# A change to a kernel

A Trainium2 kernel in raw Bass. Each change is traced through the code before it is run; then its result is given, and at the end why.

## The inputs

From the reference program:

~~~python
kernel_name = 'mk_sandwich_d1_jaxref_r8_5de0bf'
~~~

The reference program's inputs, by name, type and shape:

~~~text
L0_attn_x: float32 [4, 1024, 128]
L0_attn_ln_g: float32 [128]
L0_attn_ln_b: float32 [128]
L0_attn_wq: float32 [128, 1024]
L0_attn_bq: float32 [1024]
L0_attn_wk: float32 [128, 1024]
L0_attn_bk: float32 [1024]
L0_attn_wv: float32 [128, 1024]
L0_attn_bv: float32 [1024]
L0_attn_w0: float32 [1024, 128]
L0_attn_b0: float32 [128]
L0_ffn_router_w: float32 [8, 128]
L0_ffn_lora_down: float32 [8, 16, 128]
L0_ffn_lora_up: float32 [8, 128, 16]
~~~

## The kernel

This version passes the check below. Parts that the changes do not touch are left out, as marked.

~~~python
import concourse.bass as bass
from concourse import mybir
from contextlib import ExitStack
def sandwich_kernel(nc, x, ln_gb, w_pairs, qk_bias, bv, w0, b0, router_t, down_t, up_r, out, sums_dram):
    fp32, fp32r, bf16 = mybir.dt.float32, mybir.dt.float32r, mybir.dt.bfloat16
    ALU = mybir.AluOpType
    ACT = mybir.ActivationFunctionType
    AX = mybir.AxisListType
    P = 128
    T, E = x.shape
    B = 4
    S = T // B
    QB = S // P
    HD = w0.shape[0]
    D = 64
    PAIRS = HD // P
    N = B * PAIRS
    HALF = S // 2
    EXPERTS = router_t.shape[1]
    RANK = P // EXPERTS
    EPS = 1e-5
    SCALE = D ** -0.5
    MASKED = -1e30
    FAR, NEAR, ONE, LITTLE = -2.0 ** 120, -2.0 ** 33, 1.0, 2.0 ** -87
    THREE = [2.0 ** -100, 2.0 ** -50, 1.0]
    BEFORE_ALL, IS_FIRST, IS_SECOND = -2.0 ** 126, -2.0 ** 76, -2.0 ** 26
# ... lines 27 to 30 left out
    T_STEPS = [range(0, 3), range(3, 7), range(7, 10)]
    BLOCKS = [[(0, 512, 512, 0, False)], [(0, 0, 512, 0, True)], [(1, 512, 512, 0, False)],
# ... lines 33 to 35 left out
    BLOCK_STEPS = len(BLOCKS)
    S_STEPS = [(1, range(3, 6)), (1, range(6, 9)), (2, range(0, 3))]
# ... lines 38 to 43 stand in the diff
    SUMMED = [s for s in range(STEPS) if s not in FIRST]
    LAST_SUMS = [(N - 1, s) for s in (4, 5, 6, 8, 9)]
# ... lines 46 to 51 left out
    def fills(t, g):
        found = []
        c, i = divmod(t, PAIRS)
        after, before = 1 <= c < B, c < B - 1
# ... lines 56 to 73 left out
        if after and (i, g) == (6, 1):
            found.append((("mix", c - 1, 0), y))
# ... lines 76 to 83 stand in the diff
            filled[t, g] = dict(count)
            for use, bank in fills(t, g):
# ... lines 86 to 89 left out
    def place(user):
        SPOT[user] = len(SPOT) % 3
        BEFORE[user] = holder.get(SPOT[user])
        holder[SPOT[user]] = user
# ... lines 94 to 102 stand in the diff
            for s in blocks:
                for h in range(2 * (t + ahead < N)):
                    place(("S", t + ahead, s, h))
            for use, bank in fills(t, g):
                if bank == "sc":
# ... lines 108 to 114 stand in the diff
            return ctx.enter_context(nc.sbuf_tensor(name, shape, dt))
        def ps(name, shape, dt=fp32):
            return ctx.enter_context(nc.psum_tensor(name, shape, dt))
        def sem(name):
            return ctx.enter_context(nc.semaphore(name))
        ident = sb("ident", [P, P])
        ident_bf = sb("ident_bf", [P, P], bf16)
        which = sb("which", [P, P], bf16)
        keys_before = sb("keys_before", [P, P], bf16)
# ... lines 124 to 126 left out
        key_mask = sb("key_mask", [P, HALF], bf16)
# ... lines 128 to 132 left out
        router_sb = sb("router_sb", [P, EXPERTS])
        down_sb = sb("down_sb", [P, P])
# ... lines 135 to 141 stand in the diff
        w0_sb = sb("w0_sb", [P, PAIRS, E])
        wqk_high, wqk_low = (sb(f"wqk_{i}", [P, PAIRS, 2, P], fp32r) for i in ("high", "low"))
        wv_high, wv_low = (sb(f"wv_{i}", [P, PAIRS, P], fp32r) for i in ("high", "low"))
        x_high, x_low = (sb(f"x_{i}", [P, S], fp32r) for i in ("high", "low"))
        q_high, q_low, k_high, k_low = ([sb(f"{n}{i}", [P, S], fp32r) for i in range(3)]
                                        for n in ("q_high", "q_low", "k_high", "k_low"))
# ... lines 148 to 154 stand in the diff
        shift_t = sb("shift_t", [32, P], bf16)
        shift_row = [sb(f"shift_row{i}", [P, S], bf16) for i in range(2)]
# ... lines 157 to 166 left out
        x_a = sb("x_a", [P, QB, E])
        y_a = sb("y_a", [P, QB, E])
        z_a = x_a
        x_b = sb("x_b", [P, QB, E])
# ... lines 171 to 178 stand in the diff
        s_small, s_const, s_w_high, s_w_low = (sem(n) for n in ("s_small", "s_const", "s_w_high", "s_w_low"))
        s_w = [sem("s_w_first"), sem("s_w_rest")]
        s_x = [sem("s_x_first"), sem("s_x_second")]
        s_xa, s_xb, s_cols, s_zero = sem("s_xa"), sem("s_xb"), sem("s_cols"), sem("s_zero")
# ... lines 183 to 189 stand in the diff
        s_lm, s_ge, s_gate, s_dg, s_upg, s_f = (sem(n) for n in ("s_lm", "s_ge", "s_gate", "s_dg", "s_upg", "s_f"))
        s_tail_free = sem("s_tail_free")
        s_n3, s_res, s_out = sem("s_n3"), sem("s_res"), sem("s_out")
        s_last_add, s_last_sum, s_last_out, s_last_prev, s_last_r, s_last_u, s_last_turn, s_last_logit, s_last_down, s_last_up = (
            sem(n) for n in ("s_last_add", "s_last_sum", "s_last_out", "s_last_prev", "s_last_r", "s_last_u", "s_last_turn",
                             "s_last_logit", "s_last_down", "s_last_up"))
        s_last_inv, s_last_f, s_last_n3, s_last = sem("s_last_inv"), sem("s_last_f"), sem("s_last_n3"), sem("s_last")
        s_bvw, s_zeros = sem("s_bvw"), sem("s_zeros")
        s_fill = {bank: sem(f"s_fill_{bank}") for bank in ("sc", 0, 1)}
# ... lines 199 to 204 stand in the diff
            sem(n) for n in ("s_o", "s_sums", "s_inv", "s_inv_out", "s_inv_row", "s_norm"))
        added = [total[:, 0, (N - 1) % 2], total[:, 1, N % 2]]
# ... lines 207 to 213 stand in the diff
        def at(*use):
            bank, _ = USE[use]
            return sc[:, SPOT[use], :] if bank == "sc" else st[bank][:].rearrange("p h q -> p (h q)")
        def wait_filled(eng, *use):
            bank, index = USE[use]
            eng.wait_ge(s_fill[bank], index + 1)
        def wait_taken(eng, *use):
            bank, index = USE[use]
            eng.wait_ge(s_free[bank], index + 1)
        def root_count(norm, c):
            order = ROOTS
            for b in range(B):
                for _, _, n, ahead in ROOT_TIMES:
                    of = b + 1 if ahead else b - 1
                    if 0 <= of < B and (n > 1 or of > 0):
                        order += 1
# ... lines 230 to 236 stand in the diff
            return ring[:, ring_count(n, s) % RING]
        def ring_count(n, s):
            return n * len(SUMMED) + SUMMED.index(s)
        SUMS = sum(len(TILES[s]) for s in SUMMED)
        def sums_before(s):
# ... lines 242 to 247 stand in the diff
            def load_x(dst, c, done):
                sp.dma_start(dst[:], x[bass.ds(c * S, S), :].rearrange("(t p) e -> p t e", p=P)).then_inc(done, 16)
            def load_weights(first, count):
# ... lines 251 to 263 stand in the diff
                for g in range(4):
                    sp.dma_start(sums[:, g, :], sums_row[32 * g:32 * g + 1, :].rearrange("o (p i) -> o p i", i=4)
                                 ).then_inc(s_sums, 16)
            def spread_sums(n):
                sp.wait_ge(s_inv, n + 1)
# ... lines 269 to 279 left out
            for dst, src in ((ln_col[:], ln_gb), (bias_col[:], qk_bias.rearrange("a p n -> p a n"))):
                sp.dma_start(dst, src).then_inc(s_cols, 16)
            load_weights(0, 2)
            load_weights(2, 6)
            for dst, src in ((router_sb[:], router_t), (both_ways[:], down_t), (up_sb[:], up_r),
                             (b0_row[:], b0.to_broadcast([P, E])),
                             (w0_sb[:], w0.rearrange("(a p) e -> p a e", p=P))):
# ... lines 287 to 293 stand in the diff
                    gather_sums(t - 1)
                    spread_sums(t - 1)
                if i == 1 and c > 0:
                    if c > 1:
                        sp.wait_ge(s_res, c - 1)
                        sp.dma_start(out[(c - 2) * S:(c - 1) * S, :].rearrange("(t p) e -> p t e", p=P),
# ... lines 300 to 306 stand in the diff
                    load_x(x_a, min(c + 2, B - 1), s_xa)
                if t < N - 1:
                    move_shift(t + 1)
            sp.wait_ge(s_res, B - 1)
            sp.dma_start(out[(B - 2) * S:(B - 1) * S, :].rearrange("(t p) e -> p t e", p=P), res_b[:]).then_inc(s_out, 16)
# ... lines 312 to 317 left out
        def _(pool):
# ... lines 319 to 325 left out
            nc.gpsimd.affine_select(out=ident_bf[:], in_=ident_bf[:], compare_op=ALU.not_equal, fill=1.0, base=0,
                                    pattern=[[-1, P]], channel_multiplier=1).then_inc(s_const, 1)
            nc.gpsimd.memset(which[:], 0.0)
            nc.gpsimd.memset(keys_before[:], 0.0)
            nc.gpsimd.memset(pick[:], 0.0)
# ... lines 331 to 336 stand in the diff
            def pool_link(ins):
                pool_links[0] += 1
# ... lines 339 to 354 stand in the diff
                reach(pool, s_r, c - 1)
                nc.gpsimd.tensor_tensor(acc[c % 2][:], y_a[:], b0_row[:].unsqueeze(1).to_broadcast([P, QB, E]),
                                        ALU.add).then_inc(s_y, 1)
            def add_res(c):
                pool.wait_ge(s_n3, c + 1)
                nc.gpsimd.tensor_tensor(res_b[:], res_b[:], x_b[:], ALU.add).then_inc(s_res, 1)
# ... lines 361 to 374 left out
            def low_w(part, pairs):
                pool.wait_ge(s_w_high, part + 1)
                nc.gpsimd.tensor_tensor(wqk_low[:, pairs], wt[:, pairs, 0:2 * P].rearrange("p a (b c) -> p a b c", b=2),
                                        wqk_high[:, pairs].bitcast(fp32), ALU.subtract)
                nc.gpsimd.tensor_tensor(wv_low[:, pairs], wt[:, pairs, 2 * P:],
                                        wv_high[:, pairs].bitcast(fp32), ALU.subtract).then_inc(s_w_low, 1)
            def gate_constants():
                nc.gpsimd.affine_select(out=earlier[:], in_=earlier[:], compare_op=ALU.is_ge, fill=0.0, base=-1,
                                        pattern=[[1, EXPERTS], [-1, EXPERTS]], channel_multiplier=0)
                pool_link(nc.gpsimd.affine_select(out=own[:], in_=own[:], compare_op=ALU.is_ge, fill=0.0, base=0,
                                                  pattern=[[-RANK, EXPERTS]], channel_multiplier=1))
                nc.gpsimd.affine_select(out=own[:], in_=own[:], compare_op=ALU.is_ge, fill=0.0, base=RANK - 1,
# ... lines 387 to 394 stand in the diff
                                            base=0, pattern=[[-1, P]], channel_multiplier=2)
                    pool_link(nc.gpsimd.affine_select(out=keys_before[rows, :], in_=keys_before[rows, :],
                                                      compare_op=ALU.is_ge, fill=FAR, base=0, pattern=[[1, P]],
# ... lines 398 to 405 stand in the diff
                                                          pattern=[[-1, P]], channel_multiplier=3))
                    pool_link(nc.gpsimd.affine_select(out=pick_masked[rows, :], in_=pick_masked[rows, :],
                                                      compare_op=ALU.is_ge, fill=BEFORE_ALL, base=6, pattern=[[1, P]],
# ... lines 409 to 413 left out
                    nc.gpsimd.affine_select(out=pick_masked[rows, :], in_=pick_masked[rows, :], compare_op=ALU.is_gt, fill=1.0,
                                            base=-1, pattern=[[0, P]], channel_multiplier=1)
                    last = nc.gpsimd.affine_select(out=pick[rows, :], in_=pick[rows, :], compare_op=ALU.is_gt, fill=1.0,
                                                   base=-1, pattern=[[0, P]], channel_multiplier=1)
# ... lines 418 to 434 stand in the diff
                for g in range(3):
                    for slot, stretch, norm, ahead in ROOT_TIMES:
# ... lines 437 to 460 left out
        def _(pe):
            made = {}
            def need(semaphore, count):
                if count > made.get(semaphore, 0):
                    made[semaphore] = count
                    pe.wait_ge(semaphore, count)
# ... lines 467 to 480 left out
            def turn_four(src, a, bank):
                for j in range(4):
                    last = nc.tensor.transpose(bank[:, j * P:(j + 1) * P], src[:, 4 * a + j, :], ident[:])
                return last
            def project(weight, n, products=range(6)):
                b, p = divmod(n, PAIRS)
                if b:
                    need_taken("z", b, 0)
                need(s_w_low, 1 if p < 2 else 2)
                use = ("qk"[weight], n, 0)
                if products[0] == 0:
                    next_use(use)
                high, low = wqk_high[:, p, weight, :], wqk_low[:, p, weight, :]
                for c, part in (divmod(product, 3) for product in products):
                    if not b:
                        need(s_xlow, c + 1)
                    dst, tokens = at(*use)[:, c * HALF:(c + 1) * HALF], slice(c * HALF, (c + 1) * HALF)
                    last = nc.tensor.matmul(dst, low if part == 1 else high, (x_high if part else x_low)[:, tokens],
                                            start=(part == 0), stop=(part == 2))
                return last
            def project_v(n, part):
# ... lines 502 to 508 left out
                for a in range(4):
# ... lines 510 to 512 left out
                    nc.tensor.matmul(dst, x_high[:, tokens], low, start=False, stop=False)
                    last = nc.tensor.matmul(dst, x_high[:, tokens], high, start=False, stop=True)
# ... lines 515 to 524 stand in the diff
                by_products = masked_by_products(n, s)
                banks = [sc[:, SPOT["S", n, s, h], :] for h in range(2)]
                rows = [slice(h * D, (h + 1) * D) for h in range(2)]
                for i, k0, w, col, diagonal in BLOCKS[s]:
                    for h in range(2):
                        last = nc.tensor.matmul(banks[h][:, col:col + w], q_high[n % 3][rows[h], i * P:(i + 1) * P],
                                                k_high[n % 3][rows[h], k0:k0 + w], start=True,
                                                stop=not (diagonal and by_products))
                    for h in range(2 * (diagonal and by_products)):
                        last = nc.tensor.matmul(banks[h][:, col:col + P], which[rows[h], :], keys_before[rows[h], :],
                                                start=False, stop=True)
                last.then_inc(s_score, 1)
            def score_t(n, s):
# ... lines 538 to 545 stand in the diff
                rows = [slice(h * D, (h + 1) * D) for h in range(2)]
# ... lines 547 to 613 left out
            def out_before(a):
                need(s_norm, N - 1)
                need(s_exp, STEPS * N - 1)
                need(s_free[0], filled[N, 0][0])
                for t in range(4 * a, 4 * a + 4):
# ... lines 619 to 627 stand in the diff
                for t in range(QB):
                    last = nc.tensor.matmul(at("out", n, 0)[:, t * P:(t + 1) * P], o_norm[:, t * P:(t + 1) * P],
# ... lines 630 to 637 left out
            def fill(use, bank):
# ... lines 639 to 641 left out
                if kind in ("q", "k"):
                    last = project("qk".index(kind), n)
# ... lines 644 to 650 stand in the diff
                    last = project_out(n)
                elif kind == "c0":
# ... lines 653 to 677 left out
                last.then_inc(s_fill[bank], 1)
            def unread(count):
                for _ in range(count):
# ... lines 681 to 719 stand in the diff
                    blocks, tiles = iter(blocks), iter(T_STEPS[g])
                    for kind in ORDER[g] if t else FIRST_ORDER[g]:
                        s = next(blocks if kind == "S" else tiles)
# ... lines 723 to 756 left out
        def _(act):
            act.wait_ge(s_const, 1)
            nc.scalar.activation(inv_sums[:, 0, 0:1], ones[:, 0:1], ACT.Exp)
            lines = [0]
            def take_z(src, tokens):
                lines[0] += 1
                nc.scalar.activation(src, src, ACT.Identity, bias=ln_col[:, 1:2], scale=ln_col[:, 0:1]).then_inc(s_zt_out, 1)
# ... lines 764 to 773 stand in the diff
                if place == 6:
                    act.wait_ge(s_root, root_count(0, b))
                    act.wait_ge(s_y, b)
                    norm_apply(0, y_a, x_a, low)
# ... lines 778 to 787 stand in the diff
                    reach(act, s_out, 16 * b)
                    norm_apply(2, res_b, acc[b % 2], low)
                elif place == 9:
                    norm_apply(2, res_b, acc[b % 2], high).then_inc(s_r, 1)
                elif place == 14:
                    act.wait_ge(s_root, root_count(3, b))
# ... lines 794 to 801 left out
            def exponentials(n, s):
                w = in_width(s)
                act.wait_ge(s_st, STEPS * n + s + 1)
                if s in FIRST:
                    if n > 1:
# ... lines 807 to 824 stand in the diff
                last.then_inc(s_zero, 1)
            def take_o(n, half):
                act.wait_ge(s_pv, STEPS * n + LAST[half] + 1)
                reach(act, s_norm, n - 1)
                nc.scalar.copy(o_raw[n % 2][:, half * HALF:(half + 1) * HALF], po[:]).then_inc(s_o, 1)
# ... lines 830 to 839 left out
            def take(use, bank):
# ... lines 841 to 845 left out
                if kind in ("q", "k"):
                    dst, w = (q_high, 0) if kind == "q" else (k_high, 1)
                    reach(act, s_st, STEPS * (n - 2))
                    nc.scalar.activation(dst[n % 3][:], src, ACT.Identity,
                                         bias=bias_col[:, n % PAIRS, w:w + 1]).then_inc(s_high, 1)
                elif kind == "v":
                    reach(act, s_pv, STEPS * (2 * n - 2))
# ... lines 853 to 859 stand in the diff
                    nc.scalar.copy(sums_row[:], src).then_inc(s_free[bank], 1)
                elif kind == "z":
                    take_z(src, slice(0, S))
                elif kind == "u":
                    nc.scalar.copy(u_t[:], src).then_inc(s_free[bank], 1)
                    wait_taken(act, *use)
                    spread_first(u_t)
                elif kind == "mix":
# ... lines 868 to 881 stand in the diff
            act.wait_ge(s_xt, 1)
            take_z(st[0][:, 1, :], slice(HALF, S))
            def take_half(dst, weight, half):
                tokens = slice(half * HALF, (half + 1) * HALF)
# ... lines 886 to 901 stand in the diff
                for g in range(3):
# ... lines 903 to 949 left out
        def _(dve):
            links = [0]
            def link(ins):
                links[0] += 1
# ... lines 954 to 960 stand in the diff
                for t in tiles:
                    last = nc.vector.bn_aggr(m[:, t, 0:2], stats[norm][:, t, :])
# ... lines 963 to 973 stand in the diff
                    reach(dve, s_shift, n)
                for h in range(2):
                    bank = sc[:, SPOT["S", n, s, h], :]
                    if s == 6 and masked_by_products(n, s):
                        last = nc.vector.tensor_reduce(least[:, h, 5:15:9], bank.rearrange("p (a k) -> p a k", a=2), AX.X,
                                                       ALU.max, negate=True)
                        last.then_inc(s_max, 1)
                        continue
                    for i, k0, w, col, diagonal in BLOCKS[s]:
                        a = 2 * i + diagonal if i < 4 else i + 8
                        if diagonal and not masked_by_products(n, s):
                            last = nc.vector.tensor_tensor_reduce(bank[:, col:col + w], bank[:, col:col + w], key_mask[:, 0:w], -1.0, 3e38,
                                                                  ALU.add, ALU.min, least[:, h, a:a + 1])
                        else:
                            last = nc.vector.tensor_reduce(least[:, h, a:a + 1], bank[:, col:col + w], AX.X, ALU.max,
# ... lines 989 to 995 stand in the diff
            def take_logits(bank, free, count):
                nc.vector.tensor_copy(gate[:, 0, :], bank).then_inc(free, 1)
                dve.wait_ge(free, count)
# ... lines 999 to 1005 stand in the diff
                link(nc.vector.tensor_tensor(rank8[:, 0], others, mine, ALU.is_equal))
# ... lines 1007 to 1054 left out
            def high_w(pairs, count):
                dve.wait_ge(s_w[count], 16)
                nc.vector.tensor_copy(wqk_high[:, pairs], wt[:, pairs, 0:2 * P].rearrange("p a (b c) -> p a b c", b=2))
                nc.vector.tensor_copy(wv_high[:, pairs], wt[:, pairs, 2 * P:]).then_inc(s_w_high, 1)
            low, high = range(4), range(4, 8)
            nc.vector.memset(zeros[:], 0.0).then_inc(s_zeros, 1)
            dve.wait_ge(s_x[0], 16)
            norm_stats(0, x_a, low).then_inc(s_var, 1)
# ... lines 1063 to 1073 stand in the diff
                nc.vector.tensor_tensor(x_low[:, half], st[0][:, a, :], x_high[:, half].bitcast(fp32),
                                        ALU.subtract).then_inc(s_xlow, 1)
            def before_scores(b, place):
                if place == 2:
                    dve.wait_ge(s_xa, 16 * b)
# ... lines 1079 to 1089 stand in the diff
                    norm_stats(2, acc[b % 2], low)
                elif place == 5:
                    norm_stats(2, acc[b % 2], high).then_inc(s_var, 1)
# ... lines 1093 to 1105 left out
            def add_last(a):
# ... lines 1107 to 1119 left out
                else:
                    dve.wait_ge(s_exp, STEPS * n + 9)
                    first, eighth = total[:, 1, n % 2], tile_of(n, 8)
                    nc.vector.tensor_copy(spare[:, :, 384:HALF], first[:, :, 384:HALF])
                    link(add(spare[:, :, 0:384], first[:, :, 0:384], eighth[:, :, 0:384]))
# ... lines 1125 to 1139 stand in the diff
                    ahead, blocks = firsts(t, g)
                    for k, s in enumerate(blocks):
# ... lines 1142 to 1249 left out
~~~

## The check

Each version is built for the chip and then run in the instruction-level simulator with its race detector on. The run must end, and the outputs must be finite and agree with the reference within bounds. A version can fail by a data race, a semaphore race, a deadlock, NaN or inf, wrong values, a read of memory that it has not written, or a refusal by the build. The simulator fills memory that was never written with NaN and refuses most reads of bytes that still belong to an earlier tile. The race detector takes semaphore waits and drains, with what follows from them, as order. Queue order serves between TensorE's matmuls and transposes, except in the row-tile case below; on another engine it does not order a compute instruction's write after an earlier compute instruction's read, whatever the distance. It also counts as data races, when nothing orders them, two engines on one PSUM bank and 32-partition quadrant, reads included; two matmuls from different row tiles of one tiling mode into one bank and quadrant; and two Pool instructions in which different Q7 cores both read or both write the same 16 partitions, the cores being counted from each operand's start partition. A wait on an engine's compute instruction covers its earlier compute instructions. Most reads of SBUF or PSUM bytes last written under another tensor's name are refused, padding included.

## Change 1, to the kernel above

~~~diff
--- before.py
+++ after.py
@@ -38,6 +38,7 @@
     ORDER = ["STSTTS", "STTSTTS", "STSTTS"]
     FIRST_S_STEPS = [(1, range(1, 5)), (1, range(5, 9)), (2, range(0, 3))]
     FIRST_ORDER = ["TSTSTSS", "STSTTSTS", "STSTTS"]
+    EARLY_STEPS = 7
     RING = 5
     FIRST = [0, 7]
     LAST = [6, 9]
@@ -76,8 +77,8 @@
         if after and (i, g) == (6, 2):
             found.append((("up", c - 1, 0), y))
         return found
-    USE = {("q", 0, 0): (1, 0), ("k", 0, 0): (0, 0), ("q", 1, 0): (1, 1), ("k", 1, 0): (0, 1), ("m", 0, 0): ("sc", 0)}
-    count = {"sc": 1, 0: 2, 1: 2}
+    USE = {("q", 0, 0): (1, 0), ("k", 0, 0): (0, 0), ("q", 1, 0): (1, 1), ("k", 1, 0): (0, 1), ("m", 0, 0): ("sc", 0), ("m", 0, 1): ("sc", 1)}
+    count = {"sc": 2, 0: 2, 1: 2}
     filled = {}
     for t in range(N):
         for g in range(3):
@@ -94,9 +95,11 @@
     for s in range(BLOCK_STEPS):
         for h in range(2):
             place(("S", 0, s, h))
-    place(("m", 0, 0))
+        if s == EARLY_STEPS:
+            place(("m", 0, 0))
     for h in range(2):
         place(("S", 1, 0, h))
+    place(("m", 0, 1))
     for t in range(N):
         for g in range(3):
             ahead, blocks = firsts(t, g)
@@ -108,7 +111,7 @@
                     place(use)
     def halves(n, s, h):
         return 2 * (BLOCK_STEPS * n + s) + h + 1
-    ROOT_TIMES = [(1, 1, 0, 1), (2, 0, 2, 0), (3, 2, 1, 1), (4, 1, 3, 0), (7, 2, 4, 0)]
+    ROOT_TIMES = [(1, 1, 0, 1), (2, 0, 2, 0), (4, 1, 3, 0), (7, 2, 4, 0)]
     ctx = ExitStack()
     with ctx:
         def sb(name, shape, dt=fp32):
@@ -135,7 +138,7 @@
         up_sb = sb("up_sb", [P, E])
         up_gated = sb("up_gated", [P, E])
         both_ways = sb("both_ways", [P, E])
-        minus_half = sb("minus_half", [P, QB])
+        minus_half = sb("minus_half", [P, QB, 2])
         earlier = sb("earlier", [P, EXPERTS, EXPERTS])
         own = sb("own", [P, EXPERTS])
         bias_col = sb("bias_col", [P, PAIRS, 2])
@@ -148,7 +151,7 @@
         v_sb = [sb(f"v_sb{i}", [P, QB, 2 * P]) for i in range(2)]
         ring = sb("ring", [P, RING, 2, HALF])
         total = sb("total", [P, 2, 2, 2, HALF])
-        wt = ring[:].rearrange("p r h q -> p (r h q)")[:, 0:PAIRS * 3 * P].rearrange("p (a b) -> p a b", a=PAIRS)
+        wt = total[:].rearrange("p a b h q -> p (a b h q)")[:, 2 * HALF:][:, 0:PAIRS * 3 * P].rearrange("p (a b) -> p a b", a=PAIRS)
         bv_wide = total[:, 1, 1].rearrange("p h q -> p (h q)").rearrange("p (a b) -> p a b", b=P)
         least = sb("least", [P, 2, 2 * QB])
         shift = sb("shift", [P, 2, 2, QB], bf16)
@@ -171,8 +174,10 @@
         res_b = sb("res_b", [P, QB, E])
         u_b = sb("u_b", [P, QB, E])
         u_t = sb("u_t", [P, S])
-        stats = [sb(f"stats{i}", [P, QB, 6]) for i in range(5)]
-        moments = [sb(f"moments{i}", [P, QB, 4]) for i in range(5)]
+        z_head = u_b
+        stats = {i: sb(f"stats{i}", [P, QB, 6]) for i in (0, 2, 3, 4)}
+        moments = {i: sb(f"moments{i}", [P, QB, 4]) for i in (2, 3, 4)}
+        first_moments = sb("first_moments", [P, QB, 7])
         sc = ps("sc", [P, 3, HALF])
         st = [ps(f"st{i}", [P, 2, HALF]) for i in range(2)]
         po = ps("po", [P, HALF])
@@ -183,7 +188,6 @@
         s_link, s_pool_link, s_zt_out = sem("s_link"), sem("s_pool_link"), sem("s_zt_out")
         s_least = sem("s_least")
         s_var, s_root = sem("s_var"), sem("s_root")
-        s_ya0 = sem("s_ya0")
         s_ya, s_y, s_z0, s_z, s_zt = sem("s_ya"), sem("s_y"), sem("s_z0"), sem("s_z"), sem("s_zt")
         s_xt, s_xhigh, s_xlow = sem("s_xt"), sem("s_xhigh"), sem("s_xlow")
         s_r, s_x1, s_u, s_ut_out, s_first = sem("s_r"), sem("s_x1"), sem("s_u"), sem("s_ut_out"), sem("s_first")
@@ -199,6 +203,7 @@
         s_free = {bank: sem(f"s_free_{bank}") for bank in ("sc", 0, 1)}
         s_high = sem("s_high")
         s_half, s_later_keys = sem("s_half"), sem("s_later_keys")
+        s_shift_half, s_first_row = sem("s_shift_half"), sem("s_first_row")
         s_score, s_max, s_shift, s_shift_row = (sem(n) for n in ("s_score", "s_max", "s_shift", "s_shift_row"))
         s_st, s_exp, s_pv, s_add = sem("s_st"), sem("s_exp"), sem("s_pv"), sem("s_add")
         s_o, s_sums, s_inv, s_inv_out, s_inv_row, s_norm = (
@@ -207,7 +212,7 @@
         by_head = [[sc[:, 1, :], sc[:, 2, :]], [st[1][:, 0, :], st[1][:, 1, :]]]
         block = ctx.enter_context(nc.Block())
         SLOTS = range(N)
-        ROOTS = 4
+        ROOTS = 3
         def reach(eng, semaphore, count):
             if count > 0:
                 eng.wait_ge(semaphore, count)
@@ -230,7 +235,7 @@
                         if (n, of) == (norm, c):
                             return order
         def last_root(norm, a):
-            return ROOTS + 5 * (B - 1) + 1 + [(2, 0), (3, 0), (2, 1), (3, 1), (4, 0), (4, 1)].index((norm, a))
+            return ROOTS + 4 * (B - 1) + 1 + [(2, 0), (3, 0), (2, 1), (3, 1), (4, 0), (4, 1)].index((norm, a))
         def tile_of(n, s):
             if s in FIRST:
                 return total[:, FIRST.index(s), n % 2]
@@ -242,6 +247,15 @@
             return sum(len(TILES[k]) for k in SUMMED if k < s)
         def half_of(s):
             return TILES[s][0][0]
+        def move_first(eng, half, h):
+            for k in range(2):
+                row, i = h * D + k, h * 16 + k * 8 + 4 * half
+                eng.dma_start(shift_row[0][row:row + 1, half * HALF:(half + 1) * HALF], shift_t[i:i + 4, :]
+                              ).then_inc(s_first_row, 16)
+        def root_and_moved(norm, t):
+            if norm < 2:
+                return first_moments[:, t, 3 + norm:4 + norm], first_moments[:, t, 5 + norm:6 + norm]
+            return moments[norm][:, t, 2:3], moments[norm][:, t, 3:4]
         @block.sync
         def _(sp):
             flat = sums_dram.rearrange("h p i -> (h p i)").rearrange("(g q) -> g q", g=4)
@@ -251,13 +265,17 @@
                 sp.dma_start(wt[:, first:first + count, :],
                              w_pairs[first:first + count, :, :].rearrange("a p n -> p a n")).then_inc(s_w[first > 0], 16)
             def move_shift(n):
-                if n < 2:
+                if n == 1:
                     sp.wait_ge(s_zero, 1)
                 wait_taken(sp, "m", n, 0)
                 reach(sp, s_st, STEPS * (n - 1))
                 for h in range(2):
                     sp.dma_start(shift_row[n % 2][h * D:h * D + 2, :], shift_t[h * 16:h * 16 + 16, :]
                                  ).then_inc(s_shift_row, 16)
+            def first_rows(half):
+                sp.wait_ge(s_zero, 1)
+                wait_taken(sp, "m", 0, half)
+                move_first(sp, half, 0)
             def gather_sums(n):
                 wait_taken(sp, "sum", n, 0)
                 reach(sp, s_inv, n)
@@ -287,7 +305,8 @@
                 sp.dma_start(dst, src).then_inc(s_small, 16)
             sp.dma_start(bv_col[:], bv.rearrange("o (a p) -> p (o a)", p=P),
                          allow_slow_non_contiguous=True).then_inc(s_small, 16)
-            move_shift(0)
+            for half in range(2):
+                first_rows(half)
             for t in SLOTS:
                 c, i = divmod(t, PAIRS)
                 if t >= 1:
@@ -300,7 +319,7 @@
                                      res_b[:]).then_inc(s_out, 16)
                     load_x(x_b, c - 1, s_xb)
                 if t == 0:
-                    sp.wait_ge(s_xt, 1)
+                    sp.wait_ge(s_ya, 1)
                     load_x(x_a, 1, s_xa)
                 if i == 6 and c < B - 1:
                     wait_filled(sp, "z", c + 1, 0)
@@ -331,6 +350,7 @@
             nc.gpsimd.memset(which_of_three[:], 0.0)
             nc.gpsimd.memset(pick_masked[:], 0.0)
             nc.gpsimd.memset(key_mask[:], 0.0)
+            nc.gpsimd.memset(shift[:], 0.0)
             nc.gpsimd.memset(earlier[:], 1.0)
             nc.gpsimd.memset(own[:], 1.0).then_inc(s_const, 1)
             pool_links = [0]
@@ -339,16 +359,35 @@
                 ins.then_inc(s_pool_link, 1)
                 pool.wait_ge(s_pool_link, pool_links[0])
             def roots_of(norm, count, part=slice(0, QB)):
+                pool.wait_ge(s_var, count - 1)
+                if norm == 0:
+                    both_roots(part, slice(0, 2))
+                    return
                 mean, variance, root, moved = (moments[norm][:, part, a:a + 1].rearrange("p t o -> p (t o)") for a in range(4))
-                pool.wait_ge(s_var, count)
-                pool_link(nc.gpsimd.tensor_tensor(root, variance, minus_half[:, part], ALU.pow))
+                pool_link(nc.gpsimd.tensor_tensor(root, variance, minus_half[:, part, 0], ALU.pow))
                 nc.gpsimd.tensor_tensor(moved, mean, root, ALU.mult).then_inc(s_root, 1)
+            def both_roots(part, norms):
+                mean, variance, root, moved = (first_moments[:, part, a:b] for a, b in ((0, 1), (1, 3), (3, 5), (5, 7)))
+                pool_link(nc.gpsimd.tensor_tensor(root[:, :, norms], variance[:, :, norms], minus_half[:, part, norms], ALU.pow))
+                for a in range(norms.start, norms.stop):
+                    last = nc.gpsimd.tensor_tensor(moved[:, :, a], mean[:, :, 0], root[:, :, a], ALU.mult)
+                last.then_inc(s_root, 1)
             def shifts(n):
                 pool.wait_ge(s_least, n + 1)
-                if n:
-                    wait_filled(pool, "m", n - 1, 0)
+                wait_filled(pool, "m", n - 1, int(n == 1))
                 pool_link(nc.gpsimd.tensor_copy(shift[:, :, 0, :], least[:, :, QB:]))
                 nc.gpsimd.tensor_tensor(shift[:, :, 1, :], least[:, :, QB:], shift[:, :, 0, :], ALU.subtract).then_inc(s_shift, 1)
+            def first_shifts(half):
+                blocks = slice(4 * half, 4 * half + 4)
+                if half:
+                    pool.wait_ge(s_max, 2 * BLOCK_STEPS)
+                    wait_filled(pool, "m", 0, 0)
+                else:
+                    pool.wait_ge(s_least, 1)
+                part = least[:, :, QB + 4 * half:QB + 4 * half + 4]
+                pool_link(nc.gpsimd.tensor_copy(shift[:, :, 0, blocks], part))
+                last = nc.gpsimd.tensor_tensor(shift[:, :, 1, blocks], part, shift[:, :, 0, blocks], ALU.subtract)
+                last.then_inc(s_shift if half else s_shift_half, 1)
             def start_acc(c):
                 pool.wait_ge(s_ya, c + 1)
                 wait_taken(pool, "c0", 0, 0)
@@ -387,8 +426,6 @@
                                         pattern=[[RANK, EXPERTS]], channel_multiplier=-1).then_inc(s_const, 1)
             def halves_of_masks():
                 pool.wait_ge(s_const, 3)
-                nc.gpsimd.affine_select(out=key_mask[:, 0:P], in_=key_mask[:, 0:P], compare_op=ALU.is_ge, fill=MASKED, base=0,
-                                        pattern=[[1, P]], channel_multiplier=-1)
                 for h in range(2):
                     rows = slice(h * D, (h + 1) * D)
                     nc.gpsimd.affine_select(out=which[rows, :], in_=which[rows, :], compare_op=ALU.not_equal, fill=LITTLE,
@@ -398,8 +435,17 @@
                                                       channel_multiplier=-2))
                     nc.gpsimd.affine_select(out=which[rows, :], in_=which[rows, :], compare_op=ALU.not_equal, fill=ONE,
                                             base=1, pattern=[[-1, P]], channel_multiplier=2)
-                    nc.gpsimd.affine_select(out=keys_before[rows, :], in_=keys_before[rows, :], compare_op=ALU.not_equal,
-                                            fill=NEAR, base=0, pattern=[[-1, P]], channel_multiplier=2)
+                    last = nc.gpsimd.affine_select(out=keys_before[rows, :], in_=keys_before[rows, :], compare_op=ALU.not_equal,
+                                                   fill=NEAR, base=0, pattern=[[-1, P]], channel_multiplier=2)
+                    if h == 0:
+                        pool_link(last)
+                last.then_inc(s_const, 1)
+                pool.wait_ge(s_const, 4)
+            def masks_of_three():
+                nc.gpsimd.affine_select(out=key_mask[:, 0:P], in_=key_mask[:, 0:P], compare_op=ALU.is_ge, fill=MASKED, base=0,
+                                        pattern=[[1, P]], channel_multiplier=-1)
+                for h in range(2):
+                    rows = slice(h * D, (h + 1) * D)
                     for j, factor in enumerate(THREE):
                         pool_link(nc.gpsimd.affine_select(out=which_of_three[rows, :], in_=which_of_three[rows, :],
                                                           compare_op=ALU.not_equal, fill=factor, base=j - 6,
@@ -418,17 +464,22 @@
                     if h == 0:
                         pool_link(last)
                 last.then_inc(s_const, 1)
-                pool.wait_ge(s_const, 4)
-            for count, (norm, part) in enumerate(((0, slice(0, 4)), (0, slice(4, 8)), (1, slice(0, 4)), (1, slice(4, 8)))):
-                roots_of(norm, count + 1, part)
-                if count == 1:
-                    low_w(0, slice(0, 2))
+                pool.wait_ge(s_const, 5)
+            pool.wait_ge(s_const, 3)
+            for a in range(2):
+                pool.wait_ge(s_var, a + 1)
+                both_roots(slice(4 * a, 4 * a + 4), slice(1, 2))
+            low_w(0, slice(0, 2))
             halves_of_masks()
+            both_roots(slice(0, QB), slice(0, 1))
+            masks_of_three()
+            gate_constants()
+            for half in range(2):
+                first_shifts(half)
             low_w(1, slice(2, 8))
-            gate_constants()
+            pool.wait_ge(s_w_low, 2)
             pool.wait_ge(s_small, 16 * 6)
             nc.gpsimd.tensor_copy(bv_wide, bv_col[:].unsqueeze(2).to_broadcast([P, PAIRS, P])).then_inc(s_bvw, 1)
-            shifts(0)
             for t in SLOTS:
                 c, i = divmod(t, PAIRS)
                 after, before = 1 <= c < B, c < B - 1
@@ -515,10 +566,13 @@
                 return last
             def score(n, s):
                 if (n, s) == (0, 0):
-                    need(s_high, 1)
-                    need(s_later_keys, 1)
+                    need(s_later_keys, 2)
+                elif (n, s) == (0, 1):
+                    need(s_later_keys, 3)
                     need(s_const, 4)
-                elif s < 2:
+                elif (n, s) == (0, 6):
+                    need(s_high, 2)
+                elif n and s < 2:
                     need(s_high, 2 * n + 2)
                 for h in range(2):
                     next_spot(("S", n, s, h))
@@ -538,8 +592,11 @@
                 half = half_of(s)
                 if s == 0:
                     need_taken("k", n, 0)
-                if s == 0:
-                    need(s_shift_row, 32 * n + 32)
+                if n == 0 and s in FIRST:
+                    need(s_const, 5)
+                    need(s_first_row, 64 * (1 + half))
+                elif s == 0:
+                    need(s_shift_row, 32 * n)
                 need(s_exp, STEPS * n + s - 1)
                 g = 0 if s < 3 else 1 if s < 7 else 2
                 need(s_free[s % 2], filled[n, g][s % 2])
@@ -619,9 +676,12 @@
                     last = nc.tensor.matmul(at_half(st[0], t), o_norm[:, t * P:(t + 1) * P], w0_sb[:, (N - 2) % PAIRS, :],
                                             start=True, stop=True)
                 last.then_inc(s_last_prev, 1)
-            def turn_shift(n):
-                need(s_shift, n + 1)
-                return nc.tensor.transpose(at("m", n, 0).bitcast(bf16)[0:32, 0:P], shift[:].rearrange("p h s i -> p (h s i)"),
+            def turn_shift(n, part):
+                if (n, part) == (0, 0):
+                    need(s_shift_half, 1)
+                else:
+                    need(s_shift, n + 1)
+                return nc.tensor.transpose(at("m", n, part).bitcast(bf16)[0:32, 0:P], shift[:].rearrange("p h s i -> p (h s i)"),
                                            ident_bf[:])
             def project_out(n):
                 need(s_norm, n + 1)
@@ -644,7 +704,7 @@
                 elif kind == "v":
                     last = project_v(n, part)
                 elif kind == "m":
-                    last = turn_shift(n)
+                    last = turn_shift(n, part)
                 elif kind == "sum":
                     last = sum_up(n)
                 elif kind == "out":
@@ -681,39 +741,45 @@
                     nc.tensor.matmul(po[:], zeros[:, 0:P], zeros[:], start=True, stop=True)
             need(s_const, 2)
             need(s_zeros, 1)
-            unread(41)
+            unread(23)
             need(s_z0, 1)
-            turn_four(z_a, 0, st[0][:, 0, :]).then_inc(s_zt, 1)
-            unread(6)
+            turn_four(z_head, 0, st[0][:, 0, :]).then_inc(s_zt, 1)
+            unread(4)
             need(s_z, 1)
-            turn_four(z_a, 1, st[0][:, 1, :]).then_inc(s_xt, 1)
-            unread(6)
+            turn_four(z_head, 1, st[0][:, 1, :]).then_inc(s_xt, 1)
+            unread(4)
             project(0, 0, range(0, 3)).then_inc(s_half, 1)
-            project(0, 0, range(3, 6)).then_inc(s_fill[1], 1)
+            unread(2)
             project(1, 0, range(3, 6)).then_inc(s_half, 1)
             project(1, 0, range(0, 3)).then_inc(s_fill[0], 1)
+            project(0, 0, range(3, 6)).then_inc(s_fill[1], 1)
+            unread(2)
             score(0, 0)
-            project(0, 1, range(0, 1))
+            unread(4)
+            score(0, 1)
+            unread(4)
+            score(0, 2)
+            unread(4)
+            score(0, 3)
+            project(1, 1, range(0, 2))
             unread(2)
-            score(0, 1)
-            project(0, 1, range(1, 2))
+            score(0, 4)
+            project(1, 1, range(2, 4))
             unread(2)
-            score(0, 2)
-            project(0, 1, range(2, 5))
-            unread(5)
-            score(0, 3)
-            project(0, 1, range(5, 6)).then_inc(s_fill[1], 1)
+            score(0, 5)
+            project(1, 1, range(4, 6)).then_inc(s_fill[0], 1)
             unread(2)
-            for s in range(4, 8):
-                score(0, s)
-                project(1, 1, range(s - 4, s - 3))
-                unread(2)
+            score(0, 6)
+            project(0, 1, range(0, 3))
+            unread(2)
+            score(0, 7)
+            project(0, 1, range(3, 6)).then_inc(s_fill[1], 1)
+            fill(("m", 0, 0), "sc")
             score(0, 8)
-            project(1, 1, range(4, 6)).then_inc(s_fill[0], 1)
             unread(6)
-            fill(("m", 0, 0), "sc")
             score(1, 0)
-            unread(12)
+            fill(("m", 0, 1), "sc")
+            unread(8)
             for t in SLOTS:
                 for g in range(3):
                     ahead, blocks = firsts(t, g)
@@ -764,10 +830,9 @@
                 act.wait_ge(s_zt_out, lines[0])
                 nc.scalar.copy(x_high[:, tokens], src).then_inc(s_xhigh, 1)
             def norm_apply(norm, dst, src, tiles):
-                m = moments[norm]
                 for t in tiles:
-                    last = nc.scalar.activation(dst[:, t, :], src[:, t, :], ACT.Identity, bias=m[:, t, 3:4],
-                                                scale=m[:, t, 2:3])
+                    root, moved = root_and_moved(norm, t)
+                    last = nc.scalar.activation(dst[:, t, :], src[:, t, :], ACT.Identity, bias=moved, scale=root)
                 return last
             low, high = range(4), range(4, 8)
             def before_scores(b, place):
@@ -778,10 +843,9 @@
                 elif place == 7:
                     norm_apply(0, y_a, x_a, high).then_inc(s_ya, 1)
                 elif place == 12:
-                    act.wait_ge(s_root, root_count(1, b))
-                    norm_apply(1, z_a, y_a, low)
+                    norm_apply(1, z_a, x_a, low)
                 elif place == 13:
-                    norm_apply(1, z_a, y_a, high).then_inc(s_z, 1)
+                    norm_apply(1, z_a, x_a, high).then_inc(s_z, 1)
             def after_scores(b, place):
                 if place == 8:
                     act.wait_ge(s_root, root_count(2, b))
@@ -807,18 +871,18 @@
                         wait_filled(act, "sum", n - 2, 0)
                     elif n == 1:
                         wait_taken(act, "c0", 0, 0)
+                    elif s > 0:
+                        act.wait_ge(s_w_low, 2)
                 else:
                     r = ring_count(n, s) - RING
                     if r >= 0:
                         n0, k = divmod(r, len(SUMMED))
                         act.wait_ge(s_add, SUMS * n0 + sums_before(SUMMED[k]) + len(TILES[SUMMED[k]]))
                         act.wait_ge(s_pv, STEPS * n0 + SUMMED[k] + 1)
-                    else:
-                        act.wait_ge(s_w_low, 2)
                 nc.scalar.activation(tile_of(n, s)[:, :, 0:w], st[s % 2][:, :, 0:w], ACT.Exp,
                                      scale=SCALE).then_inc(s_exp, 1)
             def rows_of_masks():
-                act.wait_ge(s_const, 4)
+                act.wait_ge(s_const, 5)
                 for row in shift_row:
                     last = nc.scalar.copy(row[:].rearrange("p (i q) -> p i q", q=P),
                                           which_of_three[:].unsqueeze(1).to_broadcast([P, QB, P]))
@@ -853,7 +917,9 @@
                     last = nc.scalar.copy(v_sb[n % 2][:, 4 * part:4 * part + 4, :], src.rearrange("p (a c) -> p a c", a=4))
                     last.then_inc(s_free[bank], 1)
                 elif kind == "m":
-                    reach(act, s_shift_row, 32 * n)
+                    if part or n == 1:
+                        act.wait_ge(s_first_row, 64 * (1 + n))
+                    reach(act, s_shift_row, 32 * (n - 1))
                     nc.scalar.copy(shift_t[:], src.bitcast(bf16)[0:32, 0:P]).then_inc(s_free[bank], 1)
                 elif kind == "sum":
                     reach(act, s_sums, 64 * n)
@@ -868,14 +934,7 @@
                     nc.scalar.copy(both_ways[:], src[:, 0:E]).then_inc(s_free[bank], 1)
             act.wait_ge(s_root, 1)
             act.wait_ge(s_x[0], 16)
-            norm_apply(0, y_a, x_a, low).then_inc(s_ya0, 1)
-            act.wait_ge(s_root, 2)
-            act.wait_ge(s_x[1], 16)
-            norm_apply(0, y_a, x_a, high).then_inc(s_ya, 1)
-            act.wait_ge(s_root, 3)
-            norm_apply(1, z_a, y_a, low).then_inc(s_z0, 1)
-            act.wait_ge(s_root, 4)
-            norm_apply(1, z_a, y_a, high).then_inc(s_z, 1)
+            norm_apply(1, z_head, x_a, low).then_inc(s_z0, 1)
             act.wait_ge(s_cols, 16 * 2)
             act.wait_ge(s_zt, 1)
             take_z(st[0][:, 0, :], slice(0, HALF))
@@ -886,16 +945,27 @@
                 return nc.scalar.activation(dst[0][:, tokens], at("qk"[weight], 0, 0)[:, tokens], ACT.Identity,
                                             bias=bias_col[:, 0, weight:weight + 1])
             act.wait_ge(s_half, 1)
-            take_half(q_high, 0, 0)
-            wait_filled(act, "q", 0, 0)
-            take_half(q_high, 0, 1).then_inc(s_high, 1)
+            take_half(q_high, 0, 0).then_inc(s_later_keys, 1)
             act.wait_ge(s_half, 2)
             take_half(k_high, 1, 1).then_inc(s_later_keys, 1)
             wait_filled(act, "k", 0, 0)
-            take_half(k_high, 1, 0).then_inc(s_high, 1)
+            take_half(k_high, 1, 0).then_inc(s_later_keys, 1)
+            wait_filled(act, "q", 0, 0)
+            take_half(q_high, 0, 1).then_inc(s_high, 2)
+            act.wait_ge(s_root, ROOTS)
+            act.wait_ge(s_x[1], 16)
+            norm_apply(0, y_a, x_a, range(QB)).then_inc(s_ya, 1)
             rows_of_masks()
-            for use in (("q", 1, 0), ("k", 1, 0), ("m", 0, 0)):
-                take(use, USE[use][0])
+            def first_shift(half):
+                take(("m", 0, half), "sc")
+                if half == 0:
+                    act.wait_ge(s_zero, 1)
+                wait_taken(act, "m", 0, half)
+                move_first(act, half, 1)
+            take(("k", 1, 0), 0)
+            take(("q", 1, 0), 1)
+            first_shift(0)
+            first_shift(1)
             for t in SLOTS:
                 c, i = divmod(t, PAIRS)
                 after = 1 <= c < B
@@ -954,7 +1024,7 @@
                 ins.then_inc(s_link, 1)
                 dve.wait_ge(s_link, links[0])
             def norm_stats(norm, src, tiles):
-                m = moments[norm]
+                m = moments[norm] if norm else first_moments
                 for t in tiles:
                     last = nc.vector.bn_stats(stats[norm][:, t, :], src[:, t, :])
                 link(last)
@@ -963,11 +1033,13 @@
                 link(last)
                 mean, variance = (m[:, tiles[0]:tiles[-1] + 1, a:a + 1].rearrange("p t o -> p (t o)") for a in range(2))
                 nc.vector.tensor_scalar(mean, mean, -1.0, None, ALU.mult)
+                if norm == 0:
+                    nc.vector.tensor_scalar(m[:, tiles[0]:tiles[-1] + 1, 2], variance, 1.0 + EPS, EPS * EPS, ALU.mult, ALU.add)
                 return nc.vector.tensor_scalar(variance, variance, EPS, None, ALU.add)
             def maxima(n, s):
                 dve.wait_ge(s_score, BLOCK_STEPS * n + s + 1)
-                if (n, s) == (0, 0):
-                    dve.wait_ge(s_const, 4)
+                if (n, s) == (1, 0):
+                    dve.wait_ge(s_const, 5)
                 if s == 0:
                     reach(dve, s_least, n)
                 if s == 6:
@@ -989,7 +1061,7 @@
                                                            negate=True)
                     last.then_inc(s_max, 1)
             def least_of_two(n):
-                dve.wait_ge(s_max, 2 * BLOCK_STEPS * (n + 1))
+                dve.wait_ge(s_max, 2 * (BLOCK_STEPS * n + (BLOCK_STEPS if n else EARLY_STEPS)))
                 reach(dve, s_shift, n)
                 nc.vector.tensor_reduce(least[:, :, QB:QB + 4], least[:, :, 0:QB].rearrange("p h (i a) -> p h i a", a=2), AX.X,
                                         ALU.min).then_inc(s_least, 1)
@@ -999,7 +1071,7 @@
                 nc.vector.tensor_reduce(gate[:, 1, 0:1], gate[:, 0, :], AX.X, ALU.max, negate=True).then_inc(s_lm, 1)
             def rank_logits(b):
                 if b == 0:
-                    dve.wait_ge(s_const, 5)
+                    dve.wait_ge(s_const, 6)
                 mine = gate[:, 0, :].unsqueeze(2).to_broadcast([P, EXPERTS, EXPERTS])
                 others = gate[:, 0, :].unsqueeze(1).to_broadcast([P, EXPERTS, EXPERTS])
                 nc.vector.tensor_tensor(rank8[:, 1], others, mine, ALU.is_gt)
@@ -1063,11 +1135,11 @@
             dve.wait_ge(s_x[1], 16)
             norm_stats(0, x_a, high).then_inc(s_var, 1)
             high_w(slice(0, 2), 0)
-            dve.wait_ge(s_ya0, 1)
-            norm_stats(1, y_a, low).then_inc(s_var, 1)
-            dve.wait_ge(s_ya, 1)
-            norm_stats(1, y_a, high).then_inc(s_var, 1)
-            high_w(slice(2, 8), 1)
+            dve.wait_ge(s_root, 2)
+            for t in high:
+                root, moved = root_and_moved(1, t)
+                last = nc.vector.tensor_scalar(z_head[:, t, :], x_a[:, t, :], root, moved, ALU.mult, ALU.add)
+            last.then_inc(s_z, 1)
             for a in range(2):
                 half = slice(a * 512, (a + 1) * 512)
                 dve.wait_ge(s_xhigh, a + 1)
@@ -1079,11 +1151,6 @@
                     norm_stats(0, x_a, low)
                 elif place == 3:
                     norm_stats(0, x_a, high).then_inc(s_var, 1)
-                elif place == 9:
-                    dve.wait_ge(s_ya, b + 1)
-                    norm_stats(1, y_a, low)
-                elif place == 10:
-                    norm_stats(1, y_a, high).then_inc(s_var, 1)
             def after_scores(b, place):
                 if place == 4:
                     wait_taken(dve, "out", PAIRS * (b + 1) - 1, 0)
@@ -1125,15 +1192,30 @@
                     link(add(spare[:, :, 0:P], spare[:, :, 0:P], eighth[:, :, 384:HALF]))
                     dve.wait_ge(s_exp, STEPS * N)
                     add(spare[:, :, 0:256], spare[:, :, 0:256], tile_of(n, 9)[:, :, 0:256]).then_inc(s_last_add, 1)
-            take(("q", 0, 0), 1)
+            def low_half(dst, high, weight, half):
+                tokens = slice(half * HALF, (half + 1) * HALF)
+                return nc.vector.scalar_tensor_tensor(out=dst[0][:, tokens], in0=at("qk"[weight], 0, 0)[:, tokens],
+                                                      scalar=bias_col[:, 0, weight:weight + 1],
+                                                      in1=high[0][:, tokens].bitcast(fp32), op0=ALU.add, op1=ALU.subtract)
+            dve.wait_ge(s_later_keys, 1)
+            low_half(q_low, q_high, 0, 0)
+            dve.wait_ge(s_later_keys, 2)
+            low_half(k_low, k_high, 1, 1)
             for s in range(BLOCK_STEPS):
                 maxima(0, s)
                 if s == 1:
-                    take(("k", 0, 0), 0)
-            least_of_two(0)
+                    dve.wait_ge(s_later_keys, 3)
+                    low_half(k_low, k_high, 1, 0).then_inc(s_free[0], 1)
+                if s == 3:
+                    dve.wait_ge(s_high, 2)
+                    low_half(q_low, q_high, 0, 1).then_inc(s_free[1], 1)
+                if s == EARLY_STEPS - 1:
+                    least_of_two(0)
+            high_w(slice(2, 8), 1)
+            maxima(1, 0)
+            dve.wait_ge(s_high, 4)
             take(("q", 1, 0), 1)
             take(("k", 1, 0), 0)
-            maxima(1, 0)
             for t in SLOTS:
                 c, i = divmod(t, PAIRS)
                 for g in range(3):
~~~

### Trace

1. Hunks in order.
- EARLY_STEPS = 7; USE gains ("m",0,1) with index 1 on "sc"; `count["sc"]` becomes 2; `place` order changes.
- ROOT_TIMES loses (3,2,1,1); `minus_half` becomes [P,QB,2].
- `wt` moves from `ring` into `total`, past element 1024.
- `z_head = u_b`; `stats`/`moments` become dicts; `first_moments` [P,8,7] is new.
- `s_ya0` goes; `s_shift_half` and `s_first_row` come; ROOTS becomes 3 and `last_root` uses 4.
- SP and ACT share `move_first`; `move_shift` starts at 1; `load_x` waits s_ya.
- Pool: `shift` memset, `both_roots`, `first_shifts`, masks split in two, later s_const counts.
- PE: finer needs, `turn_shift` parts, new prologue.
- ACT: z straight from x_a, s_high by 2, row waits.
- DVE: one more `tensor_scalar` in `norm_stats`, z_head high half, `low_half`, early `least_of_two`, `high_w` later.

2. Slots of "m". Do the counts agree? `s_free["sc"]` is waited at index+1: 1 for part 0, 2 for part 1. ACT takes part 0 then part 1, giving 1 and 2; the loop's uses start from count 2. The PE places S(0,7), m0, S(0,8), S(1,0), m1, which is the order `place` gives. They agree.

3. Root counts. Prologue s_root: two `both_roots` for norm 1, then one for norm 0, so 3 = ROOTS. Prologue s_var: 2. Later root number k needs s_var k-1, and `pool.wait_ge(s_var, count - 1)` says so. Four later roots per sequence match `4 * (B - 1)`. Consistent.

4. Formula for the joint norm. y = (x-m)/sqrt(v+e) has variance v/(v+e), so z's divisor is sqrt(v + e(v+e)) = sqrt(v(1+e) + e*e). The code writes `1.0 + EPS, EPS * EPS`. Columns: mean 0, variances 1:3, roots 3:5, moved 5:7; `root_and_moved(1)` reads 4 and 6, norm 0 reads 3 and 5. Values are right.

5. `wt` in `total`. 4096 elements per partition; start 1024, length 8*384 = 3072, end exactly 4096. Tile (0,0) is elements 0..1023, outside. Tile (0,7) starts at 2048 and waits `s_w_low, 2`. Pool writes `bv_wide` after `pool.wait_ge(s_w_low, 2)`. Tile (1,0) waits for the c0 take. No overlap remains open in the printed lines.

6. s_first_row from two queues: can half 1 fill half 0's count? Half 0 is 2 DMAs from SP plus 2 from ACT, 64 in all. SP's half 1 needs s_free["sc"] 2, made by ACT's take of part 1, which first does `act.wait_ge(s_first_row, 64 * (1 + n))` with n = 0, so 64. Half 1 cannot start early, and `shift_t` is not overwritten while being read. For n = 1 the wait is 128. Closed.

7. `shift` and `least`. The transpose of part 0 reads half 1 too; the new memset wrote it, and Pool passes `pool.wait_ge(s_const, 3)` before its copy. First_shifts(1) waits `wait_filled(pool, "m", 0, 0)` before overwriting. It reads least 12:16 after s_max 18; DVE rewrites these from s == 6 of n = 1 on, behind `reach(dve, s_shift, n)`. `maxima(1, 0)` rewrites column 0 only after `reach(dve, s_least, n)`, a DVE wait on DVE's own earlier read. Whether step 3 of BLOCKS holds i3's diagonal is in left-out lines; the q half needed only at step 6 fits that.

8. Masks. s_const: 3 after memsets, 4 after `halves_of_masks`, 5 after `masks_of_three`, 6 after gates. PE waits 4 at (0,1); `score_t` and ACT wait 5; `rank_logits` waits 6. The link at h == 0 separates the 64-row operands on different Q7 cores. `masked_by_products` is left out, so whether n = 0 touches `key_mask` cannot be settled.

9. s_high. `.then_inc(s_high, 2)` on an ACT instruction. The Trainium skill's overview says compute semaphores increment by 1. Nothing printed shows the builder refusing 2, so a small doubt stays; the values 2, 3, 4 suit the waits.

10. `norm_stats` on DVE. After `bn_aggr` and `link(last)`, three instructions touch `m`, then a fourth in order:
`nc.vector.tensor_scalar(mean, mean, -1.0, ...)`,
`nc.vector.tensor_scalar(m[:, ..., 2], variance, 1.0 + EPS, ...)` when norm == 0,
`return nc.vector.tensor_scalar(variance, variance, EPS, ...)`.
For tiles 0..3 the new one reads column 1 of tiles 0..3, and the last one writes these same four elements. Is anything between them? No `link`, no wait, no drain: they are neighbours. The check says queue order on an engine other than TensorE does not order a write after an earlier read. Before the change, mean and variance were disjoint columns, so none was needed. The semaphore on the last instruction (`.then_inc(s_var, 1)`) comes after both and cannot separate them. The access patterns name exactly the same bytes. This is unordered on the first call, `norm_stats(0, x_a, low)`, again for tiles 4..7, and for every later sequence.

11. Other same-engine pairs. At place 12 ACT writes x_a in place, after reading it at places 6 and 7; the removed s_root wait no longer stands there. The exponentials between, through s_exp, PE and s_st, return an order to ACT. `z_head` high half is written by DVE after s_root 2 and read by PE after s_z. SP overwrites x_a after s_ya, which covers ACT's low z read; DVE's high read is ordered through s_z, PE, ACT's prologue waits and s_ya.

12. Weighing. Counts, arithmetic and space hold. The unordered write over variance in `norm_stats` occurs on every schedule, near the start of the run, and a race detector should report it; a refusal over the increment of 2 is only possible. A data race is forecast.

Verdict before the run: it fails with a data race (chance of passing: 8 in 100).

### Result

The version passed the check. It also gave the right result on a Trainium2 chip.

## Why change 1 passed

A near version failed with a data race:

~~~text
RaceCondition: Single-core race (core 0)
WRITE(total) without proper synchronization with prior op READ(total) which is Pool instruction #61, but this WRITE is only synchronized with Pool instructions through #59.
Prior Instruction I-763 :  PL TensorTensor wait:S[s_w_high]>=2 out=[dt.float32r@wqk_low_set+512:[[2048, 128], [1, 1536]]] in=[dt.float32@total_set+1792:[[4096, 128], [384, 6], [1, 256]], dt.float32@wqk_high_set+512:[[2048, 128], [1, 1536]]] op=AluOpType.subtract 
Current Instruction I-766 :  PL TensorCopy wait:S[s_small]>=96 out=[dt.float32@total_set+3072:[[4096, 128], [1, 1024]]] in=[dt.float32@bv_col_set:[[8, 128], [1, 8], [0, 128]]]  update:S[s_bvw]++1
~~~

From that version to this one:

~~~diff
--- before.py
+++ after.py
@@ -360,5 +360,5 @@
                 pool.wait_ge(s_pool_link, pool_links[0])
             def roots_of(norm, count, part=slice(0, QB)):
-                pool.wait_ge(s_var, count)
+                pool.wait_ge(s_var, count - 1)
                 if norm == 0:
                     both_roots(part, slice(0, 2))
@@ -478,4 +478,5 @@
                 first_shifts(half)
             low_w(1, slice(2, 8))
+            pool.wait_ge(s_w_low, 2)
             pool.wait_ge(s_small, 16 * 6)
             nc.gpsimd.tensor_copy(bv_wide, bv_col[:].unsqueeze(2).to_broadcast([P, PAIRS, P])).then_inc(s_bvw, 1)
@@ -1061,5 +1062,5 @@
                     last.then_inc(s_max, 1)
             def least_of_two(n):
-                dve.wait_ge(s_max, 2 * (BLOCK_STEPS * n + EARLY_STEPS))
+                dve.wait_ge(s_max, 2 * (BLOCK_STEPS * n + (BLOCK_STEPS if n else EARLY_STEPS)))
                 reach(dve, s_shift, n)
                 nc.vector.tensor_reduce(least[:, :, QB:QB + 4], least[:, :, 0:QB].rearrange("p h (i a) -> p h i a", a=2), AX.X,
@@ -1213,4 +1214,5 @@
             high_w(slice(2, 8), 1)
             maxima(1, 0)
+            dve.wait_ge(s_high, 4)
             take(("q", 1, 0), 1)
             take(("k", 1, 0), 0)
~~~

The easiest place to break is the new home of `wt`. The change moves it from `ring` into `total` at element 1024, where it ends at 4096, so its tail shares bytes with `bv_wide`, elements 3072 to 4095. Pool reads `wt` in `low_w(1, slice(2, 8))` and then writes `bv_wide` by `tensor_copy`.

The near version lacked `pool.wait_ge(s_w_low, 2)`. Its message names that pair. I-763 reads `total_set+1792` (1024 + 2*384) in six runs of 256 with step 384, the last ending at 3968. I-766 writes 1024 elements from 3072. The write waited only for `s_small`, and was ordered with Pool only through #59, while the read is #61. In the version that passed, the wait meets an increment on the second subtract of `low_w`, and a wait on an engine's compute instruction covers its earlier compute instructions. The deciding rule is the check's own: queue order on Pool does not order a write after an earlier read.

Tile (0, 7), elements 2048 to 3071, shares other bytes with `wt`. ACT is held off them by `act.wait_ge(s_w_low, 2)`.

The DVE pair in `norm_stats` was not reported. The message does not treat it. Likely the difference is that the DVE writer itself reads `variance` in place, whereas I-766 does not read `total`.

The trace in hindsight. Step 10 went wrong. It took `nc.vector.tensor_scalar(variance, variance, EPS, None, ALU.add)` after the new read of `variance` as a certain race. The two stand with no wait between them, as it says, but the pass refutes step 12's "a race detector should report it". Step 10 also speaks of three instructions "then a fourth", while the printed code has three after `link(last)`. It assumed that the stated rule also applies when the writer reads exactly the bytes it overwrites. Its own quotation shows `variance` as both output and input of the last instruction, a feature that should have lowered the certainty. No printed rule states this exception, so the explanation stays likely; a variant with a writer that does not read `variance` is not run.

Step 5 reached the real risk and quoted the line that closes it, though without the range that `wt` and `bv_wide` share, 3072 to 4095.

Step 8 gives a wrong reason for the link at `h == 0`. Counted from each operand's start partition, both 64-row halves use the same first four Q7 cores, on disjoint partitions.

Step 9 left a doubt over `.then_inc(s_high, 2)`. The Trainium skill's overview gives 1 for compute semaphores, yet this version built, and passed in the simulator and on the chip, so an increment of 2 is no fault here.

To carry over. When a buffer is moved under another view of one tensor, compute the shared bytes and find a completion wait between the old reader and the new writer, even on one Pool queue. Treat an in-place writer after a same-engine read as less certain to be reported than a writer that does not read those bytes.
